# Moving the second-to-last attention step from PE transposes to the squares path: transposes, hi/lo splits and their semaphores in the kernel's tail

A Trainium2 kernel in raw Bass, reviewed for correctness before it was run.

## The reference

~~~python
import numpy as np
import jax
import jax.numpy as jnp
def _softmax(x, axis=-1):
    return jax.nn.softmax(x, axis=axis)
def _gelu(x):
    return jax.nn.gelu(x, approximate=True)
def _silu(x):
    return jax.nn.silu(x)
def _sigmoid(x):
    return jax.nn.sigmoid(x)
def _layernorm(x, axis=-1, eps=1e-05):
    m = jnp.mean(x, axis=axis, keepdims=True)
    v = jnp.var(x, axis=axis, keepdims=True)
    return (x - m) / jnp.sqrt(v + eps)
def _scatter_add(tgt, idx, src, axis=0):
    return tgt.at[idx].add(src)
def _segment_sum(src, seg, n):
    return jax.ops.segment_sum(src, seg, n)
kernel_name = 'mk_xattn_seq_d1_seqx_r4_bcb896'
def setup_inputs(seed: int=0):
    np.random.seed(seed)
    _w = jnp.asarray
    def _rec_inputs():
        import jax
        import jax.numpy as jnp
        _rk = jax.random.key(seed)
        x = -0.0009896 + 1 * jax.random.normal(jax.random.fold_in(_rk, 1), (8, 256, 256), jnp.float32)
        _lenS = 256 - jax.random.randint(jax.random.fold_in(_rk, 7), (8,), 0, max(1, 256 // 4) + 1, jnp.int32)
        _lenS2 = 256 - jax.random.randint(jax.random.fold_in(_rk, 8), (8,), 0, max(1, 256 // 4) + 1, jnp.int32)
        _ctx_768P = jax.random.normal(jax.random.fold_in(_rk, 11), (8, 16, 192), jnp.float32)
        _ctx_768c = jax.random.dirichlet(jax.random.fold_in(_rk, 511), 0.3 * jnp.ones((16,), jnp.float32), (8, 256))
        _ctx_768t = jnp.einsum('bsk,bkd->bsd', _ctx_768c, _ctx_768P)
        _ctx_768t = _ctx_768t * jax.lax.rsqrt(jnp.mean(jnp.square(_ctx_768t)) + 1e-12) * 0.953939
        ctx_768 = 0.00095986 + 0.999812 * (_ctx_768t + 0.3 * jax.random.normal(jax.random.fold_in(_rk, 611), (8, 256, 192), jnp.float32))
        _validS = jnp.arange(256)[None, :] < _lenS[:, None]
        _validS2 = jnp.arange(256)[None, :] < _lenS2[:, None]
        _causal = jnp.tril(jnp.ones((256, 256), dtype=bool))
        mask_BxS2_if1 = jnp.where(jnp.ones((8, 256), dtype=bool), 1, 0).astype(jnp.int32)
        return (x, ctx_768, mask_BxS2_if1)
    x, ctx_768, mask_BxS2_if1 = _rec_inputs()
    def _L0_xattn_setup():
        import jax, jax.numpy as jnp
        import numpy as np
        import math
        H = 8
        D = 256
        D_I = 256
        D_L = 192
        EPS = 1e-05
        key = jax.random.key(seed)
        ks = jax.random.split(key, 8)
        B, NQ, NK = (8, 196, 128)
        img_embed = jax.random.normal(ks[0], (B, NQ, D_I), dtype=jnp.float32)
        sent_embed = jax.random.normal(ks[1], (B, NK, D_L), dtype=jnp.float32)
        atten_mask = jnp.ones((B, NK), dtype=jnp.int32)
        Wq = jax.random.normal(ks[2], (D_I, H * D), dtype=jnp.float32) * (1.0 / math.sqrt(D_I))
        Wk = jax.random.normal(ks[3], (D_L, H * D), dtype=jnp.float32) * (1.0 / math.sqrt(D_L))
        Wv = jax.random.normal(ks[4], (D_L, H * D), dtype=jnp.float32) * (1.0 / math.sqrt(D_L))
        Wo = jax.random.normal(ks[5], (H * D, D_I), dtype=jnp.float32) * (1.0 / math.sqrt(H * D))
        gamma = jnp.ones((D_I,), dtype=jnp.float32)
        beta = jnp.zeros((D_I,), dtype=jnp.float32)
        return {'img_embed': img_embed, 'sent_embed': sent_embed, 'atten_mask': atten_mask, 'Wq': Wq, 'Wk': Wk, 'Wv': Wv, 'Wo': Wo, 'gamma': gamma, 'beta': beta}
    _L0_xattn_all = _L0_xattn_setup()
    _L0_xattn_in = {k: v for k, v in _L0_xattn_all.items() if k in ('Wq', 'Wk', 'Wv', 'Wo', 'gamma', 'beta')}
    del _L0_xattn_all
    return {'x': x, 'ctx_768': ctx_768, 'mask_BxS2_if1': mask_BxS2_if1, 'L0_xattn_Wq': _L0_xattn_in['Wq'], 'L0_xattn_Wk': _L0_xattn_in['Wk'], 'L0_xattn_Wv': _L0_xattn_in['Wv'], 'L0_xattn_Wo': _L0_xattn_in['Wo'], 'L0_xattn_gamma': _L0_xattn_in['gamma'], 'L0_xattn_beta': _L0_xattn_in['beta']}
def reference(x, ctx_768, mask_BxS2_if1, L0_xattn_Wq, L0_xattn_Wk, L0_xattn_Wv, L0_xattn_Wo, L0_xattn_gamma, L0_xattn_beta):
    import jax
    import jax.numpy as jnp
    def _L0_xattn_ref(img_embed, sent_embed, atten_mask, Wq, Wk, Wv, Wo, gamma, beta):
        import jax, jax.numpy as jnp
        import numpy as np
        import math
        H = 8
        D = 256
        D_I = 256
        D_L = 192
        EPS = 1e-05
        B = img_embed.shape[0]
        Q = (img_embed @ Wq).reshape(B, -1, H, D).transpose(0, 2, 1, 3)
        K = (sent_embed @ Wk).reshape(B, -1, H, D).transpose(0, 2, 1, 3)
        V = (sent_embed @ Wv).reshape(B, -1, H, D).transpose(0, 2, 1, 3)
        score = jnp.einsum('bhqd,bhkd->bhqk', Q, K) / math.sqrt(D)
        mask = (atten_mask != 0)[:, None, None, :]
        score = jnp.where(mask, score, -jnp.inf)
        attn = jax.nn.softmax(score, axis=-1)
        ctx = jnp.einsum('bhqk,bhkd->bqhd', attn, V).reshape(B, -1, H * D)
        out = ctx @ Wo + img_embed
        mu = jnp.mean(out, axis=-1, keepdims=True)
        var = jnp.var(out, axis=-1, keepdims=True)
        return (out - mu) * jax.lax.rsqrt(var + EPS) * gamma + beta
    x = _L0_xattn_ref(x, ctx_768, mask_BxS2_if1, L0_xattn_Wq, L0_xattn_Wk, L0_xattn_Wv, L0_xattn_Wo, L0_xattn_gamma, L0_xattn_beta)
    return x
_drawn_inputs = setup_inputs
def setup_inputs(seed=0):
    import zlib
    import numpy as np
    out = dict(_drawn_inputs(seed))
    spreads = {'L0_xattn_gamma': (1.0, 0.2), 'L0_xattn_beta': (0.0, 0.1)}
    factors = {}
    for name, (base, spread) in spreads.items():
        noise = np.random.default_rng([zlib.crc32(name.encode()), seed]).standard_normal(out[name].shape)
        drawn = base * np.exp(spread * noise) if base else spread * noise
        out[name] = jnp.asarray(drawn.astype(out[name].dtype))
    for name, factor in factors.items():
        out[name] = (out[name] * factor).astype(out[name].dtype)
    return out
~~~

## The kernel before

This version passed the check below.

Parts that the change does not touch are left out, as marked.

~~~python
from contextlib import ExitStack
import numpy as np
import concourse.bass as bass
from concourse import mybir
F32 = mybir.dt.float32
F32R = mybir.dt.float32r
I32 = mybir.dt.int32
ALU = mybir.AluOpType
ACT = mybir.ActivationFunctionType
P = 128
B = 8
S = 256
KV = 256
H = 8
D = 256
DI = 256
DL = 192
EPS = 1e-5
SCALE = 1.0 / D ** 0.5
UP = DL - P
PAIRS = H // 2
STEPS = B * PAIRS
QT = S // P
KT = KV // P
IT = DI // P
DT = D // P
PW = 2 * P + 2 * UP
MASKED = -3.0e38
WARMING = 4
LAG = 3
OUT_LAG = LAG + 1
SQ = 32
SQUARES = KV // SQ
ROWS = P // SQ
EARLY = 5
def attention_kernel(nc, xT, x, ctxT, ctx, mask, wqT, wkT, wvT, wo, gamma, beta, out, scratch):
    es = ExitStack()
    with es:
        def sb(name, shape, dt=F32):
            return es.enter_context(nc.sbuf_tensor(name, shape, dt))
        def bank(name, shape):
            return es.enter_context(nc.psum_tensor(name, shape, F32))
        def sem(name):
            return es.enter_context(nc.semaphore(name))
# ... lines 45 to 115 left out
        def places(name, t):
            if not (isinstance(t, int) and t == STEPS - 2):
                return {"tL": (tL_bank, tL_hi[:], tL_lo[:]),
                        "tU": (tU_bank, tU_hi[:], tU_lo[:])}[name]
# ... lines 120 to 134 left out
        out_stored = sem("out_stored")
        constants = sem("constants")
        zeros_made = sem("zeros_made")
        A_product = sem("A_product")
# ... lines 139 to 161 left out
        pT_in = [sem(f"pT_in{n}") for n in range(2)]
        pT_done = sem("pT_done")
        pT_hi_done = sem("pT_hi_done")
        pT_split = sem("pT_split")
        t_product = sem("t_product")
        t_hi_done = sem("t_hi_done")
# ... lines 168 to 185 left out
        def _(sp):
# ... lines 187 to 231 left out
            def load_residual(b):
                sp.wait_ge(out_bank_read, b + 1)
                load_x_res(b)
            def carry_squares(t, j, raw_free=True):
                sp.wait_ge(squares_done, 2 * t + 2)
                sp.dma_start(scratch[j].rearrange("i c k jj r -> (i c) (k jj r)"),
                             squares[:].rearrange("p s n r -> p (s n r)")).then_inc(squares_stored, 16)
                sp.wait_ge(squares_stored, 16 * t + 16)
                if raw_free:
                    sp.wait_ge(pT_split, 2 * (t - 2) + 2)
                for jj in range(ROWS):
                    sp.dma_start(pT_raw[j % 2][SQ * jj:SQ * (jj + 1)].rearrange("c k i n r -> c k i (n r)"),
                                 scratch[j][:, :, :, jj, :].rearrange("i c k r -> c k i r")).then_inc(pT_in[j % 2], 16)
            load_ahead(1)
            carry_squares(0, 0, raw_free=False)
            carry_squares(1, 1, raw_free=False)
            carry_squares(2, 2)
            carry_squares(3, 3)
            load_ctx_ahead(1)
            carry_squares(4, 0)
            with sp.Fori(1, B - 1) as b:
                load_ahead(b + 1)
                carry_squares(PAIRS * b + 1, 1)
                carry_squares(PAIRS * b + 2, 2)
                carry_squares(PAIRS * b + 3, 3)
                load_ctx_ahead(b + 1)
                load_residual(b)
                carry_squares(PAIRS * b + 4, 0)
                store_out(b - 1)
            carry_squares(STEPS - 3, 1)
            load_residual(B - 1)
            store_out(B - 2)
            for q in range(QT):
                sp.wait_ge(y_out_done, QT * (B - 1) + 1 + q)
                sp.dma_start(out[B - 1][:, q, :], y_last[:, q, :]).then_inc(out_stored, 16)
            sp.wait_ge(out_stored, 16 * (B + QT))
        @block.tensor
        def _(pe):
            def split_products(into, pairs, first=True, last=True, shared=False):
                for n, (stationary, moving) in enumerate(pairs):
                    ins = nc.tensor.matmul(into, stationary, moving, start=first and n == 0,
                                           stop=last and n == len(pairs) - 1, skip_group_check=shared)
                return ins
            def fold_A(h):
                if h < 2:
                    pe.wait_ge(q_head_in[h], 32)
                elif h % 2 == 0:
                    pe.wait_ge(q_weights_in[h // 2], 32)
                if h >= len(fold_banks):
                    pe.wait_ge(A_split, 2 * (h - len(fold_banks)) + 2)
                dst = fold_banks[h % len(fold_banks)][:].rearrange("p a c -> p (a c)")
                for i in range(IT):
                    for d in range(DT):
                        ins = nc.tensor.matmul(dst[:, i * DL:(i + 1) * DL],
                                               wq_raw[:, h * DT + d, i * P:(i + 1) * P],
                                               wk_raw[:, h * DT + d, :], start=d == 0, stop=d == DT - 1)
                ins.then_inc(A_product, 1)
            def fold_C(j):
                pe.wait_ge(o_weights_in[j], 32)
                if j == 0:
                    pe.wait_ge(A_split, 2 * H)
                if j >= 2:
                    pe.wait_ge(C_split, 2 * (PAIRS - 1 - j) + 2)
                lower, upper = fold_C_banks(j)
                for hh in range(2):
# ... lines 297 to 308 left out
            def query_products(t, j, b):
                if j == 0:
                    pe.wait_ge(xT_split, b + 1)
                col = j * PW
                def tile(into, at):
# ... lines 314 to 317 left out
                    return split_products(into, pairs)
                tile(gU_bank[:, 0, :], col + 2 * P).then_inc(g_product, 1)
                tile(gL_bank[:, 0, :], col)
                tile(gL_bank[:, 1, :], col + P).then_inc(g_product, 1)
            def scores(t, j, b, heads=(0, 1)):
                L_hi, L_lo, U = g_tiles(t)
                if j == 0:
                    pe.wait_ge(ctxT_split, b + 1)
                for hh in heads:
                    if hh == 0:
                        pe.wait_ge(g_hi_done, 3 * t + 3)
                        pe.wait_ge(g_split, 3 * t + 2)
                    for q in range(QT):
                        rows = slice(q * P, (q + 1) * P)
                        hi, lo, up = L_hi[:, hh, rows], L_lo[:, hh, rows], U[:, hh, rows]
                        split_products(score_bank[hh][:, q, :],
                                       [(up, ctxT_hi[:, 1, :]), (up, ctxT_lo[:, 1, :]),
                                        (hi, ctxT_hi[:, 0, :]), (hi, ctxT_lo[:, 0, :])], last=False)
                        if hh == 0 and q == 0:
                            pe.wait_ge(g_split, 3 * t + 3)
                        ins = split_products(score_bank[hh][:, q, :], [(lo, ctxT_hi[:, 0, :])], first=False)
                    ins.then_inc(scores_done, 1)
            def transposes(t):
                for hh in range(2):
                    pe.wait_ge(probs_done, 2 * t + 1 + hh)
                    if t == STEPS - 1:
                        pe.wait_ge(pT_split, 2 * t - 1 + hh)
                    for k in range(KT):
                        for q in range(QT):
                            ins = nc.tensor.transpose(pT_banks[hh][:, k, q * P:(q + 1) * P],
                                                      probs[t % 2][:, hh * QT + q, k * P:(k + 1) * P],
                                                      ident[:])
                    ins.then_inc(pT_done, 1)
            def context_products(t, j, b):
                if j == 0:
                    pe.wait_ge(C_split, 2 * (PAIRS - 1))
                    pe.wait_ge(ctx_split, 2 * b + 2)
                hi, lo, tL, tU = pT_hi[j % 2], pT_lo[j % 2], places("tL", t)[0], places("tU", t)[0]
                def halves(into, stationary, moving, first=False, last=False):
                    if isinstance(t, int) and t == 0:
                        return split_products(into[:], [(stationary, moving)], first=first, last=last)
                    for hh in range(2):
                        ins = split_products(into[:, hh, :], [(stationary, moving[:, hh, :])],
                                             first=first and hh == 0, last=last, shared=True)
                    return ins
                pe.wait_ge(pT_hi_done, 2 * t + 2)
                if isinstance(t, int) and t == STEPS - 1:
                    for k in range(KT):
                        halves(tU, ctxU[:, k, :], hi[:, k], first=k == 0)
                    pe.wait_ge(pT_split, 2 * t + 2)
                    for k in range(KT):
                        upper = halves(tU, ctxU[:, k, :], lo[:, k], last=k == KT - 1)
                    upper.then_inc(t_product, 1)
                    for k in range(KT):
                        halves(tL, ctxL_hi[:, k, :], hi[:, k], first=k == 0)
                        halves(tL, ctxL_lo[:, k, :], hi[:, k])
                        lower = halves(tL, ctxL_hi[:, k, :], lo[:, k], last=k == KT - 1)
                    lower.then_inc(t_product, 1)
                    return
                for k in range(KT):
                    halves(tL, ctxL_hi[:, k, :], hi[:, k], first=k == 0)
                    halves(tL, ctxL_lo[:, k, :], hi[:, k])
                if isinstance(t, int) and STEPS - 4 <= t < STEPS - 2:
                    pe.wait_ge(tU_summed, 2 * t)
                for k in range(KT):
                    halves(tU, ctxU[:, k, :], hi[:, k], first=k == 0)
                by_squares = not (isinstance(t, int) and t >= STEPS - 2)
                for k in range(KT):
                    pe.wait_ge(pT_split, 2 * t + (k + 1 if by_squares else 2))
                    end = k == KT - 1
                    lower = halves(tL, ctxL_hi[:, k, :], lo[:, k], last=end)
                    if end:
                        lower.then_inc(t_product, 1)
                    upper = halves(tU, ctxU[:, k, :], lo[:, k], last=end)
                upper.then_inc(t_product, 1)
            def output_lower(t, j, b, q):
                _, L_hi, L_lo = places("tL", t)
                own = isinstance(t, int) and t >= STEPS - PAIRS
                if j == 0 and q == (1 if own else 0):
                    pe.wait_ge(out_bank_read, b + 1)
                if j == 0:
                    pe.wait_ge(C_split, 2 * PAIRS)
                pe.wait_ge(t_split, 2 * t + 1)
                rows = slice(q * P, (q + 1) * P)
                pairs = []
                for hh in range(2):
                    hi, lo, h = L_hi[:, hh, rows], L_lo[:, hh, rows], 2 * j + hh
                    pairs += [(hi, CL_hi[:, h]), (hi, CL_lo[:, h]), (lo, CL_hi[:, h])]
                split_products(output(t, q), pairs, first=j == 0 and (q == 0 or own), last=False, shared=True)
            def output_upper(t, j, q):
                _, U_hi, U_lo = places("tU", t)
                pe.wait_ge(t_split, 2 * t + 2)
                rows = slice(q * P, (q + 1) * P)
                hi, lo = U_hi[:, rows], U_lo[:, rows]
# ... lines 412 to 423 left out
            def step(t, j, b, folds=()):
# ... lines 425 to 427 left out
                query_products(t + 1, ja, ba)
                if not (isinstance(t, int) and t < OUT_LAG):
                    output_products(t - OUT_LAG, j, b - 1)
                for pair in folds:
                    fold_C(pair)
                if not (isinstance(t, int) and t < LAG):
                    context_products(t - LAG, jb, bb)
            pe.wait_ge(zeros_made, 1)
            for _ in range(WARMING):
                nc.tensor.matmul(score_bank[0][:, 0, :], zeros[:, 0:P], zeros[:], start=True, stop=True)
            for h in range(H - 2):
                fold_A(h)
            pe.wait_ge(A_split, 4)
            query_products(0, 0, 0)
            for h in range(H - 2, H):
                fold_A(h)
            for t in range(PAIRS):
                step(t, t, 0, folds=[t])
            for t in range(PAIRS, PAIRS + 2):
                step(t, t % PAIRS, t // PAIRS)
            with pe.Fori(1, B - 1) as b:
                step(PAIRS * b + 2, 2, b)
                step(PAIRS * b + 3, 3, b)
                step(PAIRS * b + 4, 0, b + 1)
                step(PAIRS * b + 5, 1, b + 1)
            step(STEPS - 2, 2, B - 1)
            scores(STEPS - 1, 3, B - 1)
            output_lowers(STEPS - 5, 3, B - 2)
            context_products(STEPS - 4, 0, B - 1)
            output_uppers(STEPS - 5, 3)
            pe.wait_ge(constants, 3)
            transposes(STEPS - 2)
            output_lowers(STEPS - 4, 0, B - 1)
            context_products(STEPS - 3, 1, B - 1)
            output_uppers(STEPS - 4, 0)
            transposes(STEPS - 1)
            output_lowers(STEPS - 3, 1, B - 1)
            context_products(STEPS - 2, 2, B - 1)
            output_uppers(STEPS - 3, 1)
            context_products(STEPS - 1, 3, B - 1)
            output_products(STEPS - 2, 2, B - 1)
            for q in range(QT):
                output_lower(STEPS - 1, 3, B - 1, q)
                output_upper(STEPS - 1, 3, q).then_inc(out_product, 1)
        @block.scalar
        def _(act):
            def hi_part(dst, src):
                return nc.scalar.activation(dst, src, ACT.Copy)
            def A_hi_part(h):
                act.wait_ge(A_product, h + 1)
                src = fold_banks[h % len(fold_banks)][:].rearrange("p a c -> p (a c)")[:, 0:IT * DL] \
                    .rearrange("p (i f) -> p i f", i=IT)
                low = (h // 2) * PW + (h % 2) * P
                up = (h // 2) * PW + 2 * P + (h % 2) * UP
                hi_part(A_hi[:, :, low:low + P], src[:, :, 0:P]).then_inc(A_hi_done, 1)
                hi_part(A_hi[:, :, up:up + UP], src[:, :, P:DL]).then_inc(A_hi_done, 1)
            def C_hi_part(j):
                lower, upper = fold_C_banks(j)
                act.wait_ge(C_product, 2 * j + 1)
                hi_part(CL_hi[:, 2 * j:2 * j + 2, :], lower[:]).then_inc(C_hi_done, 1)
                act.wait_ge(C_product, 2 * j + 2)
                hi_part(CU_hi[:, j, :], upper[:, 0, :]).then_inc(C_hi_done, 1)
            def ctxT_hi_part(b):
                act.wait_ge(ctxT_in, 16 * b + 16)
                hi_part(ctxT_hi[:], ctxT_raw[:]).then_inc(ctxT_hi_done, 1)
            def gU_hi_part(t):
                act.wait_ge(g_product, 2 * t + 1)
                U = g_tiles(t)[2]
                hi_part(U[0:UP, 0, :], gU_bank[0:UP, 0, :]).then_inc(g_hi_done, 1)
                hi_part(U[UP:P, 1, :], gU_bank[UP:P, 0, :]).then_inc(g_hi_done, 1)
            def gL_hi_part(t):
                act.wait_ge(g_product, 2 * t + 2)
                hi_part(g_tiles(t)[0], gL_bank[:]).then_inc(g_hi_done, 1)
            def exponentials(t, j, heads=(0, 1)):
                if not (isinstance(t, int) and t < 2):
                    act.wait_ge(squares_done, 2 * (t - 1))
                for n in [QT * hh + q for hh in heads for q in range(QT)]:
                    act.wait_ge(max_done, 4 * t + 1 + n)
                    nc.scalar.activation(probs[j % 2][:, n, :], neg_scores[:, n, :], ACT.Exp,
                                         bias=neg_max[:, n:n + 1], scale=-1.0,
                                         accum_out=row_sum[:, n:n + 1]).then_inc(exp_done, 1)
            def xT_hi_part(b):
                act.wait_ge(xT_in, 16 * b + 16)
                hi_part(xT_hi[:], xT_raw[:]).then_inc(xT_hi_done, 1)
            def pT_hi_part(t, j):
                if isinstance(t, int) and t >= STEPS - 2:
                    for hh in range(2):
                        act.wait_ge(pT_done, 2 * (t - STEPS + 2) + 1 + hh)
                        hi_part(pT_hi[j % 2][:, :, hh, :], pT_banks[hh][:]).then_inc(pT_hi_done, 1)
                    return
                act.wait_ge(pT_in[j % 2], 16 * ROWS // 2 * (t - j % 2) + 16 * ROWS)
                for k in range(KT):
                    hi_part(pT_hi[j % 2][:, k].rearrange("p hh (q i r) -> p (hh q) i r", q=QT, i=ROWS),
                            pT_raw[j % 2][:, k].rearrange("p i n r -> p n i r")).then_inc(pT_hi_done, 1)
            def ctx_hi_part(b):
                act.wait_ge(ctx_in, 16 * b + 16)
                lower, upper = ctx_raw[:, :, 0:P], ctx_raw[:, :, P:DL]
                hi_part(ctxL_hi[:], lower).then_inc(ctx_hi_done, 1)
                hi_part(ctxU[:, :, 0:UP], upper).then_inc(ctx_hi_done, 1)
            def tL_hi_part(t, nth=1):
                act.wait_ge(t_product, 2 * t + nth)
                L_bank, L_hi, _ = places("tL", t)
                hi_part(L_hi, L_bank[:]).then_inc(t_hi_done, 1)
            def tU_move(t, nth=2):
                act.wait_ge(t_product, 2 * t + nth)
                U_bank = places("tU", t)[0]
                nc.scalar.activation(tU_moved[0:UP, :], U_bank[UP:P, 0, :], ACT.Copy).then_inc(tU_share_moved, 1)
                nc.scalar.activation(tU_moved[UP:P, :], U_bank[0:UP, 1, :], ACT.Copy).then_inc(tU_share_moved, 1)
            def t_hi_part(t):
                tL_hi_part(t)
                tU_move(t)
            def tU_hi_part(t):
                act.wait_ge(tU_summed, 2 * t + 2)
                if isinstance(t, int) and STEPS - 4 <= t < STEPS - 2:
                    act.wait_ge(out_product, t)
                hi_part(places("tU", t)[1], tU[:]).then_inc(t_hi_done, 1)
            def step(t, j, b, folds=()):
                before = not (isinstance(t, int) and t < OUT_LAG)
                if before:
                    t_hi_part(t - OUT_LAG)
                if j == PAIRS - 1 and not (isinstance(t, int) and t < PAIRS):
                    ctx_hi_part(b)
                exponentials(t, j, heads=[0])
# ... lines 551 to 556 left out
                gL_hi_part(t + 1)
                if j == 2 and not (isinstance(b, int) and b == B - 1):
                    xT_hi_part(b + 1)
                if isinstance(t, int) and t == 1:
                    ctx_hi_part(b)
                if not (isinstance(t, int) and t < LAG - 1):
                    pT_hi_part(t - LAG + 1, (j - LAG + 1) % PAIRS)
                for pair in folds:
                    C_hi_part(pair)
            for h in range(2):
                tiles = slice(h * DT, (h + 1) * DT)
                act.dma_start(wq_raw[:, tiles], wqT[:, tiles]).then_inc(q_head_in[h], 16)
            A_hi_part(0)
            A_hi_part(1)
# ... lines 571 to 580 left out
            for t in range(PAIRS, PAIRS + 2):
                step(t, t % PAIRS, t // PAIRS)
            with act.Fori(1, B - 1) as b:
                step(PAIRS * b + 2, 2, b)
                step(PAIRS * b + 3, 3, b)
# ... lines 586 to 606 left out
        def _(dve):
# ... lines 608 to 632 left out
            def gU_lo_part(t, hh):
                dve.wait_ge(g_hi_done, 3 * t + 1 + hh)
                own, other = (slice(0, UP), slice(UP, P))[::1 if hh == 0 else -1]
                U = g_tiles(t)[2]
# ... lines 637 to 642 left out
                for hh in heads:
                    dve.wait_ge(mask_ready, b + 1)
                    dve.wait_ge(scores_done, 2 * t + 1 + hh)
                    waited()
                    for q in range(QT):
                        n = hh * QT + q
                        nc.vector.tensor_tensor_reduce(
                            out=neg_scores[:, n, :], in0=score_bank[hh][:, q, :], in1=mask_bias[:],
                            scale=-SCALE, scalar=3.0e38, op0=ALU.add, op1=ALU.min,
                            accum_out=neg_max[:, n:n + 1]).then_inc(max_done, 1)
            def inverse_sum(t, hh):
                if isinstance(t, int) and t == STEPS - 1:
                    dve.wait_ge(probs_done, 2 * t - 1 + hh)
                dve.wait_ge(exp_done, 4 * t + QT * (hh + 1))
                nc.vector.reciprocal(inv_sum[:, QT * hh:QT * hh + QT],
                                     row_sum[:, QT * hh:QT * hh + QT]).then_inc(inv_done, 1)
            def transpose_squares(t, j, hh):
                if hh == 0 and not (isinstance(t, int) and t == 0):
                    dve.wait_ge(squares_stored, 16 * t)
                dve.wait_ge(probs_done, 2 * t + 1 + hh)
                rows = slice(QT * hh, QT * hh + QT)
                nc.vector.transpose(squares[:, :, rows, :].rearrange("p s n c -> p n s c"),
                                    probs[j % 2][:, rows, :].rearrange("p n (s c) -> p n s c", c=SQ)) \
                    .then_inc(squares_done, 1)
            def pT_lo_part(t):
                if t == STEPS - 2:
                    dve.wait_ge(pT_split, 2 * t)
                for hh in range(2):
                    dve.wait_ge(pT_hi_done, 2 * t + 1 + hh)
                    lo_part(pT_lo[t % 2][:, :, hh, :], pT_banks[hh][:], pT_hi[t % 2][:, :, hh, :]).then_inc(pT_split, 1)
            def t_lo_part_lower(t):
                dve.wait_ge(t_hi_done, 2 * t + 1)
                L_bank, L_hi, L_lo = places("tL", t)
                lo_part(L_lo, L_bank[:], L_hi).then_inc(t_split, 1)
            def tU_sum(t):
                if isinstance(t, int) and t >= STEPS - 4:
                    dve.wait_ge(t_split, 2 * t)
                dve.wait_ge(tU_share_moved, 2 * t + 2)
                for hh, part in enumerate((slice(0, UP), slice(UP, P))):
                    nc.vector.tensor_tensor(tU[part, :], places("tU", t)[0][part, hh, :], tU_moved[part, :],
                                            ALU.add).then_inc(tU_summed, 1)
            def t_lo_part_upper(t):
                dve.wait_ge(t_hi_done, 2 * t + 2)
                _, U_hi, U_lo = places("tU", t)
                lo_part(U_lo, tU[:], U_hi).then_inc(t_split, 1)
            def add_residual(b):
                dve.wait_ge(x_res_in, 16 * b + 16)
                dve.wait_ge(out_product, PAIRS * b + PAIRS)
                dve.wait_ge(out_stored, 16 * b + 16)
                nc.vector.tensor_tensor(y[:], out_bank[:], x_res[:], ALU.add).then_inc(out_bank_read, 1)
            def statistics(b):
                dve.wait_ge(out_bank_read, b + 2)
                for q in range(QT):
                    nc.vector.bn_stats(stats[:, q, :], y[:, q, :]).then_inc(stats_done, 1)
                for q in range(QT):
                    dve.wait_ge(stats_done, QT * b + q + 1)
                    waited()
                    nc.vector.bn_aggr(mean_var[:, q, :], stats[:, q, :]).then_inc(mean_done, 1)
            def centre_tile(rows, q):
                nc.vector.scalar_tensor_tensor(
                    rows[:, q, :], rows[:, q, :], mean_var[:, q, 0:1], gamma_sb[:],
                    ALU.subtract, ALU.mult).then_inc(y_scaled_done, 1)
            def normalise_tile(b, q, rows):
                dve.wait_ge(y_scaled_done, QT * b + q + 1)
                nc.vector.scalar_tensor_tensor(
                    rows[:, q, :], rows[:, q, :], rstd[:, q:q + 1], beta_sb[:],
                    ALU.mult, ALU.add).then_inc(y_out_done, 1)
            def centre(b):
                for q in range(QT):
                    if q == 0:
                        dve.wait_ge(mean_done, QT * b + QT)
                    centre_tile(y, q)
            def normalise(b):
                dve.wait_ge(rstd_done, b + 1)
                for q in range(QT):
                    normalise_tile(b, q, y)
            def step(t, j, b, ends=None, folds=()):
                before = not (isinstance(t, int) and t < OUT_LAG)
                by_squares = not (isinstance(t, int) and t >= STEPS - 2)
                if before:
                    t_lo_part_lower(t - OUT_LAG)
                maxima(t, b, heads=[0])
                if before:
                    tU_sum(t - OUT_LAG)
                inverse_sum(t, 0)
                maxima(t, b, heads=[1])
                if before:
                    t_lo_part_upper(t - OUT_LAG)
                if j == 2 and not (isinstance(b, int) and b == B - 1):
                    lower_mask(b + 1)
                inverse_sum(t, 1)
                if j == 3:
                    finish_mask(b + 1)
                if by_squares:
                    transpose_squares(t, j, 0)
                gU_lo_part(t + 1, 0)
                gU_lo_part(t + 1, 1)
                gL_lo_part(t + 1)
                if by_squares:
                    transpose_squares(t, j, 1)
                if ends is not None and j == 0:
                    centre(ends)
                if ends is not None and j == 1:
                    normalise(ends)
                if ends is not None and j == 3:
                    add_residual(ends)
                    statistics(ends)
# ... lines 750 to 758 left out
                A_lo_part(h)
            lower_mask(0)
            finish_mask(0)
            for t in range(PAIRS):
                step(t, t, 0, folds=[t])
            dve.wait_ge(affine_in, 32)
            for t in range(PAIRS, PAIRS + 2):
                step(t, t % PAIRS, t // PAIRS)
            with dve.Fori(1, B - 1) as b:
                step(PAIRS * b + 2, 2, b)
                step(PAIRS * b + 3, 3, b, ends=b - 1)
                step(PAIRS * b + 4, 0, b + 1, ends=b - 1)
                step(PAIRS * b + 5, 1, b + 1, ends=b - 1)
            step(STEPS - 2, 2, B - 1)
            t_lo_part_lower(STEPS - 5)
            maxima(STEPS - 1, B - 1, heads=[0])
            tU_sum(STEPS - 5)
            inverse_sum(STEPS - 1, 0)
            maxima(STEPS - 1, B - 1, heads=[1])
            t_lo_part_upper(STEPS - 5)
            inverse_sum(STEPS - 1, 1)
            t_lo_part_lower(STEPS - 4)
            add_residual(B - 2)
            tU_sum(STEPS - 4)
            t_lo_part_upper(STEPS - 4)
            pT_lo_part(STEPS - 2)
            t_lo_part_lower(STEPS - 3)
            tU_sum(STEPS - 3)
            statistics(B - 2)
            t_lo_part_upper(STEPS - 3)
            pT_lo_part(STEPS - 1)
            centre(B - 2)
            t_lo_part_lower(STEPS - 2)
            tU_sum(STEPS - 2)
            t_lo_part_upper(STEPS - 2)
            tU_sum(STEPS - 1)
            t_lo_part_lower(STEPS - 1)
            t_lo_part_upper(STEPS - 1)
            normalise(B - 2)
            for q in range(QT):
                dve.wait_ge(out_product, STEPS + q)
                if q == 0:
                    dve.wait_ge(x_res_in, 16 * B)
                nc.vector.tensor_tensor(y_last[:, q, :], output(STEPS - 1, q), x_res[:, q, :], ALU.add) \
                    .then_inc(out_bank_read, 1)
                dve.wait_ge(out_bank_read, B + 1 + q)
                nc.vector.bn_stats(stats[:, q, :], y_last[:, q, :]).then_inc(stats_done, 1)
                dve.wait_ge(stats_done, QT * (B - 1) + 1 + q)
                nc.vector.bn_aggr(mean_var[:, q, :], stats[:, q, :]).then_inc(mean_done, 1)
                dve.wait_ge(mean_done, QT * (B - 1) + 1 + q)
                centre_tile(y_last, q)
# ... lines 810 to 813 left out
        def _(pool):
            nc.gpsimd.memset(zeros[:], 0.0).then_inc(zeros_made, 1)
            nc.gpsimd.memset(ident[:], 0.0).then_inc(constants, 1)
            nc.gpsimd.memset(eps_col[:], EPS)
            nc.gpsimd.memset(power_col[:], -0.5).then_inc(constants, 1)
            pool.wait_ge(constants, 2)
            nc.gpsimd.affine_select(out=ident[:], in_=ident[:], compare_op=ALU.not_equal, fill=1.0, base=0,
                                    pattern=[[-1, P]], channel_multiplier=1).then_inc(constants, 1)
            def normalise_probs(t, j, heads=(0, 1)):
                for hh in heads:
# ... lines 824 to 835 left out
            def xT_lo_part(b):
                pool.wait_ge(xT_hi_done, b + 1)
                lo_part(xT_lo[:], xT_raw[:], xT_hi[:]).then_inc(xT_split, 1)
            def pT_lo_part(t, j):
                for k in range(KT):
                    pool.wait_ge(pT_hi_done, 2 * t + 1 + k)
                    nc.gpsimd.tensor_tensor(
                        pT_lo[j % 2][:, k].rearrange("p hh (q i r) -> p (hh q) i r", q=QT, i=ROWS),
                        pT_raw[j % 2][:, k].rearrange("p i n r -> p n i r"),
                        pT_hi[j % 2][:, k].rearrange("p hh (q i r) -> p (hh q) i r", q=QT, i=ROWS).bitcast(F32),
                        ALU.subtract).then_inc(pT_split, 1)
            def ctx_lo_part(b):
                pool.wait_ge(ctx_hi_done, 2 * b + 2)
# ... lines 849 to 854 left out
            def step(t, j, b, ends=None):
                if ends is not None:
                    deviation(ends)
                if j == PAIRS - 1 and not (isinstance(t, int) and t < PAIRS):
                    ctx_lo_part(b)
                normalise_probs(t, j)
                if isinstance(t, int) and t == 1:
                    ctx_lo_part(b)
                if j == PAIRS - 1 and not (isinstance(b, int) and b == B - 1):
                    ctxT_lo_part(b + 1)
                if j == 2 and not (isinstance(b, int) and b == B - 1):
                    xT_lo_part(b + 1)
                if not (isinstance(t, int) and t < LAG - 1):
                    pT_lo_part(t - LAG + 1, (j - LAG + 1) % PAIRS)
            xT_lo_part(0)
            ctxT_lo_part(0)
            for t in range(PAIRS + 2):
                step(t, t % PAIRS, t // PAIRS)
            with pool.Fori(1, B - 1) as b:
                step(PAIRS * b + 2, 2, b)
                step(PAIRS * b + 3, 3, b)
                step(PAIRS * b + 4, 0, b + 1, ends=b - 1)
                step(PAIRS * b + 5, 1, b + 1)
            step(STEPS - 2, 2, B - 1)
            ctx_lo_part(B - 1)
            normalise_probs(STEPS - 1, 3, heads=[0])
            pT_lo_part(STEPS - 3, 1)
            normalise_probs(STEPS - 1, 3, heads=[1])
            deviation(B - 2)
            for q in range(QT):
                col = slice(q, q + 1)
                pool.wait_ge(mean_done, QT * (B - 1) + 1 + q)
                nc.gpsimd.tensor_tensor(var_eps[:, col], mean_var[:, q, 1:2], eps_col[:, col], ALU.add) \
                    .then_inc(var_eps_done, 1)
                pool.wait_ge(var_eps_done, B + q)
                nc.gpsimd.tensor_tensor(rstd[:, col], var_eps[:, col], power_col[:, col], ALU.pow) \
                    .then_inc(rstd_done, 1)
def kernel(x, ctx_768, mask_BxS2_if1, L0_xattn_Wq, L0_xattn_Wk, L0_xattn_Wv, L0_xattn_Wo, L0_xattn_gamma,
           L0_xattn_beta):
    import concourse.bacc as bacc
    from concourse.bass_utils import run_bass_kernel_spmd
    def tiles(a):
        *lead, rows, cols = a.shape
        return np.ascontiguousarray(np.moveaxis(a.reshape(*lead, rows // P, P, cols), -3, -2))
    x, ctx, mask = np.asarray(x), np.asarray(ctx_768), np.asarray(mask_BxS2_if1)
    wq, wk, wv, wo = (np.asarray(w) for w in (L0_xattn_Wq, L0_xattn_Wk, L0_xattn_Wv, L0_xattn_Wo))
    ctxT = ctx.transpose(0, 2, 1)
    arrays = {
        "xT": tiles(x.transpose(0, 2, 1)),
        "x": tiles(x),
        "ctxT": tiles(np.concatenate([ctxT, ctxT[:, P:]], axis=1)),
        "ctx": tiles(ctx),
        "mask": np.ascontiguousarray(mask),
        "wqT": tiles(wq.T),
# ... lines 909 to 916 left out
    args = [nc.dram_tensor(name, a.shape, mybir.dt.from_np(a.dtype), kind="ExternalInput").ap()
            for name, a in inputs.items()]
    out = nc.dram_tensor("out", (B, P, QT, DI), F32, kind="ExternalOutput").ap()
    scratch = nc.dram_tensor("scratch", (PAIRS, ROWS, SQ, KT, ROWS, 2 * QT * SQ), F32, kind="Internal").ap()
# ... lines 921 to 925 left out
~~~

## The change

Step `STEPS - 2` used to be transposed on the tensor engine into the `pT_banks`, like the last step. This version sends it along the path that all earlier steps use: DVE transposes 32×32 squares, SP carries them through `scratch` into `pT_raw`, ACT makes the hi part and Pool the lo part. Only step `STEPS - 1` still goes through PE and PSUM. That frees PE, and DVE loses one PSUM split in the tail; waits that served the second PE transpose are dropped.

~~~diff
--- before.py
+++ after.py
@@ -258,8 +258,9 @@
                 load_residual(b)
                 carry_squares(PAIRS * b + 4, 0)
                 store_out(b - 1)
             carry_squares(STEPS - 3, 1)
+            carry_squares(STEPS - 2, 2)
             load_residual(B - 1)
             store_out(B - 2)
             for q in range(QT):
                 sp.wait_ge(y_out_done, QT * (B - 1) + 1 + q)
@@ -339,10 +340,8 @@
                     ins.then_inc(scores_done, 1)
             def transposes(t):
                 for hh in range(2):
                     pe.wait_ge(probs_done, 2 * t + 1 + hh)
-                    if t == STEPS - 1:
-                        pe.wait_ge(pT_split, 2 * t - 1 + hh)
                     for k in range(KT):
                         for q in range(QT):
                             ins = nc.tensor.transpose(pT_banks[hh][:, k, q * P:(q + 1) * P],
                                                       probs[t % 2][:, hh * QT + q, k * P:(k + 1) * P],
@@ -380,9 +379,9 @@
                 if isinstance(t, int) and STEPS - 4 <= t < STEPS - 2:
                     pe.wait_ge(tU_summed, 2 * t)
                 for k in range(KT):
                     halves(tU, ctxU[:, k, :], hi[:, k], first=k == 0)
-                by_squares = not (isinstance(t, int) and t >= STEPS - 2)
+                by_squares = not (isinstance(t, int) and t == STEPS - 1)
                 for k in range(KT):
                     pe.wait_ge(pT_split, 2 * t + (k + 1 if by_squares else 2))
                     end = k == KT - 1
                     lower = halves(tL, ctxL_hi[:, k, :], lo[:, k], last=end)
@@ -454,13 +453,12 @@
             scores(STEPS - 1, 3, B - 1)
             output_lowers(STEPS - 5, 3, B - 2)
             context_products(STEPS - 4, 0, B - 1)
             output_uppers(STEPS - 5, 3)
-            pe.wait_ge(constants, 3)
-            transposes(STEPS - 2)
             output_lowers(STEPS - 4, 0, B - 1)
             context_products(STEPS - 3, 1, B - 1)
             output_uppers(STEPS - 4, 0)
+            pe.wait_ge(constants, 3)
             transposes(STEPS - 1)
             output_lowers(STEPS - 3, 1, B - 1)
             context_products(STEPS - 2, 2, B - 1)
             output_uppers(STEPS - 3, 1)
@@ -509,11 +507,11 @@
             def xT_hi_part(b):
                 act.wait_ge(xT_in, 16 * b + 16)
                 hi_part(xT_hi[:], xT_raw[:]).then_inc(xT_hi_done, 1)
             def pT_hi_part(t, j):
-                if isinstance(t, int) and t >= STEPS - 2:
+                if isinstance(t, int) and t == STEPS - 1:
                     for hh in range(2):
-                        act.wait_ge(pT_done, 2 * (t - STEPS + 2) + 1 + hh)
+                        act.wait_ge(pT_done, 1 + hh)
                         hi_part(pT_hi[j % 2][:, :, hh, :], pT_banks[hh][:]).then_inc(pT_hi_done, 1)
                     return
                 act.wait_ge(pT_in[j % 2], 16 * ROWS // 2 * (t - j % 2) + 16 * ROWS)
                 for k in range(KT):
@@ -664,10 +662,8 @@
                 nc.vector.transpose(squares[:, :, rows, :].rearrange("p s n c -> p n s c"),
                                     probs[j % 2][:, rows, :].rearrange("p n (s c) -> p n s c", c=SQ)) \
                     .then_inc(squares_done, 1)
             def pT_lo_part(t):
-                if t == STEPS - 2:
-                    dve.wait_ge(pT_split, 2 * t)
                 for hh in range(2):
                     dve.wait_ge(pT_hi_done, 2 * t + 1 + hh)
                     lo_part(pT_lo[t % 2][:, :, hh, :], pT_banks[hh][:], pT_hi[t % 2][:, :, hh, :]).then_inc(pT_split, 1)
             def t_lo_part_lower(t):
@@ -717,9 +713,9 @@
                 for q in range(QT):
                     normalise_tile(b, q, y)
             def step(t, j, b, ends=None, folds=()):
                 before = not (isinstance(t, int) and t < OUT_LAG)
-                by_squares = not (isinstance(t, int) and t >= STEPS - 2)
+                by_squares = not (isinstance(t, int) and t == STEPS - 1)
                 if before:
                     t_lo_part_lower(t - OUT_LAG)
                 maxima(t, b, heads=[0])
                 if before:
@@ -780,9 +776,8 @@
             t_lo_part_lower(STEPS - 4)
             add_residual(B - 2)
             tU_sum(STEPS - 4)
             t_lo_part_upper(STEPS - 4)
-            pT_lo_part(STEPS - 2)
             t_lo_part_lower(STEPS - 3)
             tU_sum(STEPS - 3)
             statistics(B - 2)
             t_lo_part_upper(STEPS - 3)
@@ -879,8 +874,9 @@
             ctx_lo_part(B - 1)
             normalise_probs(STEPS - 1, 3, heads=[0])
             pT_lo_part(STEPS - 3, 1)
             normalise_probs(STEPS - 1, 3, heads=[1])
+            pT_lo_part(STEPS - 2, 2)
             deviation(B - 2)
             for q in range(QT):
                 col = slice(q, q + 1)
                 pool.wait_ge(mean_done, QT * (B - 1) + 1 + q)
~~~

## The check

The check is the build for the chip, then a run in the instruction-level simulator with its race detector on. The run must end, and the outputs must be finite and agree with the reference within bounds. The ways it can end:

A. it passes
B. a data race: two accesses to the same memory (SBUF, PSUM or DRAM) that nothing orders, a PSUM bank conflict among them
C. a semaphore race: a wait that different increments can meet, or an increment or clear that is not ordered with a wait and can change what the wait sees
D. deadlock or hang: instructions wait on each other for ever, whether the build finds the cycle, the simulator stops, or the run times out
E. NaN or inf turns up in an output or on the way
F. wrong values: finite, but they differ from the reference by more than the check allows
G. a read of memory that was never written or still holds another tile's data, or an access out of bounds
H. the build refuses the kernel: no space, an operand or instruction that the hardware rules do not allow, or a check of the builder such as low-precision accumulation
I. the chip stops the program with an error

## The review, before the run

The numbers are STEPS = 32, so step 30 moves to squares and step 31 stays on PE.

**Squares store, step 30.** `transpose_squares(30, …)` waits `squares_stored >= 480`, which is the store of step 29. `carry_squares(30, 2)` waits `squares_done >= 62`, and DVE's `step(STEPS - 2, …)` now supplies 61 and 62. Safe.

**`pT_raw[0]` reuse.** SP waits `pT_split >= 58`. Pool's `pT_lo_part(28, 0)` in its step 30 gives that, after ACT's hi part. DVE's later increments cannot meet this wait, because they come after ACT's step-30 hi part, which needs this load. Safe.

**`pT_in[0]`.** ACT waits 32·30 + 64 = 1024. Sixteen even steps times 64 make 1024. Safe.

**`pT_done`.** Only `transposes(31)` increments it, to 1 and 2, and the wait is now `1 + hh`. Safe.

**`pT_banks`.** `transposes` now fills them only once, so dropping the bank-reuse wait costs no PSUM ordering. `constants >= 3` still stands before the transposes. Safe.

**`pT_lo[1]`, step 31 over step 29.** DVE's write follows `pT_hi_done`, which follows `pT_done`. That comes from `transposes(31)`, issued after `context_products(29)`. The Trainium skill's TensorE page says matmuls complete in program order. Safe.

**`pT_hi[0]` and `pT_lo[0]`, step 30 over step 28.** `pT_done` used to order this after `context_products(28)`. Now ACT must have waited for `t_product` 58 first. DVE's tail order, with step 28's parts before step 30's, suggests ACT does so, but ACT's tail is not shown. A small risk remains.

**Deadlock.** Pool publishes both heads of `normalise_probs(31)` before `pT_lo_part(30)`. SP's new carry depends only on steps 28 to 30. DVE reaches `statistics(6)` without needing Pool's `deviation(6)`. No cycle found.

**Numerics and layout.** The squares path of step 30 uses the same views and k order as every earlier squares step.

**Least trusted: `pT_split`.** Two engines increment it. Pool now supplies 61 and 62 for step 30, and DVE supplies two more for step 31. The old code ordered the handover with `if t == STEPS - 2: dve.wait_ge(pT_split, 2 * t)`. The boundary has moved to step 31, yet the guard was deleted instead of becoming a wait for 62 at `t == STEPS - 1`. The PE wait `pe.wait_ge(pT_split, 2 * t - 1 + hh)` went too.

What remains before DVE's `pT_lo_part(31)` is `dve.wait_ge(pT_hi_done, 63 + hh)`. That traces to ACT's step-31 hi part, then `pT_done`, then `transposes(31)`, then `probs_done` 63 and 64. Pool raises those in `normalise_probs(31, …)`, which stands before `pT_lo_part(STEPS - 2, 2)` in Pool's program. ACT's step-30 hi part lets Pool start, but nothing makes DVE wait until Pool finishes. DVE's other waits in that stretch concern steps 28 and 29 or batch 6.

The victim is `context_products(30)`. It waits for 61 and then 62 through `pe.wait_ge(pT_split, 2 * t + (k + 1 …))`. With Pool's step 29 done the count is 60. DVE's two increments for `pT_lo[1]` can raise it to 62 while Pool is still writing `pT_lo[0]`, the buffer PE is about to read. Different increments can therefore meet the same wait. Pool may well win in simulated time, but that is timing and not order.

An ACT tail that took step 30's t parts before step 31's pT hi part would restore the order through PE. DVE's sequence, with `pT_lo_part(STEPS - 1)` before `t_lo_part_lower(STEPS - 2)`, argues against that.

The repair is `dve.wait_ge(pT_split, 2 * t)` in DVE's `pT_lo_part`, now for step 31.

Chances: A 12%, B 9%, C 73%, D 3%, E 0.5%, F 1%, G 0.5%, H 0.5%, I 0.5%.

Forecast: C

## The result

The version failed with a semaphore race.

~~~text
SemaphoreRace: DVE (I-2625) increments semaphore 146:pT_split from 62 to 63 and is not ordered after PE (I-1425)'s wait for it >= 61, which can be met by Pool (I-2866) (incremented it to 61) and also by this update: on hardware the wait may pass after either.
~~~

## The repair

A later version passed the same check. Against the failing version:

~~~diff
--- before.py
+++ after.py
@@ -657,18 +657,19 @@
             def transpose_squares(t, j, hh):
                 if hh == 0 and not (isinstance(t, int) and t == 0):
                     dve.wait_ge(squares_stored, 16 * t)
                 dve.wait_ge(probs_done, 2 * t + 1 + hh)
                 rows = slice(QT * hh, QT * hh + QT)
                 nc.vector.transpose(squares[:, :, rows, :].rearrange("p s n c -> p n s c"),
                                     probs[j % 2][:, rows, :].rearrange("p n (s c) -> p n s c", c=SQ)) \
                     .then_inc(squares_done, 1)
             def pT_lo_part(t):
+                dve.wait_ge(pT_split, 2 * t)
                 for hh in range(2):
                     dve.wait_ge(pT_hi_done, 2 * t + 1 + hh)
                     lo_part(pT_lo[t % 2][:, :, hh, :], pT_banks[hh][:], pT_hi[t % 2][:, :, hh, :]).then_inc(pT_split, 1)
             def t_lo_part_lower(t):
                 dve.wait_ge(t_hi_done, 2 * t + 1)
                 L_bank, L_hi, L_lo = places("tL", t)
                 lo_part(L_lo, L_bank[:], L_hi).then_inc(t_split, 1)
             def tU_sum(t):
                 if isinstance(t, int) and t >= STEPS - 4:
~~~

## Why

`pT_split` counts two increments for every attention step. Steps 0 to 30 now come from Pool's squares path, so Pool owns every count up to 2 · 31 = 62. Step 31 comes from DVE's `pT_lo_part`, which takes the counter to 63 and 64.

The consumer is `context_products(30)` on PE. Its `by_squares` is now true, so `pe.wait_ge(pT_split, 2 * t + (k + 1 if by_squares else 2))` waits for 61 at k = 0 and for 62 at k = 1. No other wait on `pT_split` in the printed code asks for 61. These waits mean that Pool has written one k half, then both, of `pT_lo[0]`.

DVE's two increments are about the other buffer, `pT_lo[1]`. Before the change, `if t == STEPS - 2:` with `dve.wait_ge(pT_split, 2 * t)` held DVE at the handover from Pool. The handover moved from step 30 to step 31, but the guard was deleted with the step-30 call.

What remained in `pT_lo_part` in front of DVE's first step-31 increment was `dve.wait_ge(pT_hi_done, 2 * t + 1 + hh)`. That leads back through ACT's step-31 hi part and `pT_done` to `transposes(31)`, and from there to `probs_done`. Pool raises `probs_done` in `normalise_probs(STEPS - 1, …)`, which stands before `pT_lo_part(STEPS - 2, 2)` in Pool's program. So nothing on that chain says that Pool has made 61 or 62.

In the run Pool got there first. The message has Pool incrementing to 61 and DVE going "from 62 to 63", which by the count is DVE's first step-31 increment. The checker objects because another timing is allowed. With Pool still at 60, DVE's increment would itself make 61 and let PE read a half of `pT_lo[0]` that Pool has not written. The k = 1 wait for 62 has the same weakness.

The repair is one line: `dve.wait_ge(pT_split, 2 * t)` at the head of `pT_lo_part`. The function is now called only for t = 31, so the value is 62. DVE makes none of the first 62 increments, so only Pool's finished work can meet that wait. After it, both PE waits are already satisfied by Pool, and a DVE increment can no longer be what meets them. This adds a real Pool-to-DVE edge, so it cures the fault. No cycle arises, because Pool's step-30 lo part needs nothing from DVE's step-31 lo part, and the repaired version passed.

The repair does not bring back the wait removed from PE's `transposes`. That one protected the reuse of `pT_banks` by a second PE transpose, and only one is left. The new `carry_squares` call, the `pT_done` numbering and the moved `constants` wait are also unchanged.

The printed evidence does not settle by how much Pool led DVE. It also does not show whether values would ever have come out wrong; the printed outcome of the failing run is the race report alone.

## On a chip

It could do harm: PE could start its step-30 products on an unwritten half of `pT_lo[0]`, which would still hold step 28's lo part, and give wrong sums with no hang. The tool message says that on hardware the wait may pass after either update, and the Trainium skill's "Trainium Architecture — The Big Picture" says engines run in parallel and synchronise only through semaphores. Whether Pool ever falls that far behind on a chip is not run.

## The review in hindsight

The review named the fault and the letter. The deciding step was to ask who makes each count of `pT_split`: "Pool now supplies 61 and 62 for step 30, and DVE supplies two more for step 31." It then walked DVE's remaining wait back to `probs_done` and saw that Pool raises this before its own step-30 lo part.

It also noticed that the deleted guard belonged at the new boundary rather than nowhere, and the repair it proposed is the line that later passed. It kept open that an unseen order in ACT's tail might restore the edge; the tool's report shows that no such edge existed. Its remark that Pool may win in simulated time agrees with the 62 to 63 step in the message. No real flaw shows.

## What to carry to other kernels

When two engines increment one counting semaphore in turn and a consumer waits for the earlier one's counts, check that the later one's first increment is ordered after the earlier one's last, for example by a guard that waits for the full count of the earlier one. If a change moves work from one producer to the other, move that guard to the new boundary instead of deleting it with the old call. For each wait value near the boundary, ask whether the other engine's increment could also reach it. A run in which the intended engine came first does not show that anything orders the two.
